# A change to a kernel

A Trainium2 kernel in raw Bass for eight cores. Each change is traced through the code before it is run; then its result is given, and at the end why.

## The inputs

From the reference program:

~~~python
kernel_name = 'mk_flamingo_gated_d1_seqx_r4_ea8c8d'
~~~

The reference program's inputs, by name, type and shape, before any split over the cores:

~~~text
x: float32 [8, 256, 1024]
ctx_4096: float32 [8, 256, 1024]
g_xattn: float32 [1]
g_ffn: float32 [1]
L0_ffn_rmsnorm_weight: float32 [1024]
L0_ffn_Wg: float32 [2752, 1024]
L0_ffn_Wu: float32 [2752, 1024]
L0_ffn_Wd: float32 [1024, 2752]
~~~

## The kernel

This version passes the check below. Parts that the changes do not touch are left out, as marked.

~~~python
import math
from contextlib import ExitStack
import concourse.bass as bass
from concourse import mybir
from concourse.alu_op_type import AluOpType as ALU
F32 = mybir.dt.float32
BF16 = mybir.dt.bfloat16
F16 = mybir.dt.float16
ACT = mybir.ActivationFunctionType
AX_X = mybir.AxisListType.X
AX_XY = mybir.AxisListType.XY
CORES = 8
P = 128
B, L, D, I = 8, 2 * P, 1024, 2752
HALF = D // 2
HEADS = HALF // P
NT = L // P
NK = D // P
NI = -(-I // P)
LAST = I - (NI - 1) * P
TOPK = int(2 * math.log(L))
MAGIC = 1.5 * 2.0 ** 23
HALF_MAGIC = 1536.0
LOW_MAGIC = MAGIC + 0x6600
QMAX = 127.0
TAKEN = -3.0e38
LN_EPS = 1e-5
RMS_EPS = 1e-6
assert 8 < TOPK < 16 and LAST == P // 2 and B == CORES
UNITS = NI + NK
WD_SLOTS = 3
SLOT_OF = [0, 1, 2, 3, 0, 1, 2, 3, 0, 1, 2, 3, 4, 5, 6, 7, 0, 1, 2, 3, 4, 5]
GU_SLOTS = 8
WD_ROOM = [0, 1, 2, 3, 4, 5, 6, 1]
WD_ROOMS = 7
WD_OVER = 8
WD_SPLIT = 14 * P
LAST_SPLIT = 7 * P
WT_SLOTS = 14
WDT_SLOTS = 6
WORK_BANKS = 4
T_SLOTS = 4
C_FWD = 0
C_FWDS = 2 * P
C_FWDU = 4 * P
C_INV = 6 * P
C_AGG = C_INV + 4 * P
C_SUM = C_AGG + 4 * P
C_IDENT = C_SUM + P
C_END = C_IDENT + P
T_FWD = 0
T_INV = 2 * P
T_IDENT = 6 * P
T_HELD = 7 * P
T_END = 9 * P
def dft_constants():
    import numpy as np
    t = np.arange(L, dtype=np.float64)[:, None]
    out = np.zeros((P, T_END), np.float64)
    for eo in range(2):
        f = (2 * np.arange(64) + eo)[None, :]
        re, im = np.cos(2 * np.pi * f * t / L), -np.sin(2 * np.pi * f * t / L)
        m = np.concatenate([re, im], axis=1)
        if eo == 0:
            m[:, 64] = np.cos(np.pi * t[:, 0])
        out[:, T_FWD + eo * P:T_FWD + (eo + 1) * P] = m[:P]
        out[P - 1, T_HELD + eo * P:T_HELD + (eo + 1) * P] = m[P - 1:].sum(axis=0)
        lag = np.arange(L)[None, :]
        c = 2 * np.cos(2 * np.pi * f.T * lag / L) / L
        s = 2 * np.sin(2 * np.pi * f.T * lag / L) / L
        inv_plain = np.concatenate([c, c], axis=0)
        inv_corr = np.concatenate([s, -s], axis=0)
        if eo == 0:
            inv_plain[0] = 1.0 / L
            inv_plain[64] = np.cos(np.pi * lag[0]) / L
            inv_corr[0] = 0.0
            inv_corr[64] = 0.0
        for kind, m in enumerate((inv_plain, inv_corr)):
            j = 2 * kind + eo
            out[:, T_INV + j * P:T_INV + (j + 1) * P] = m[:, :P]
    out[:, T_IDENT:T_IDENT + P] = np.eye(P)
    return out.astype(np.float32)
def rows(i):
    return P if i < NI - 1 else LAST
def tiles_of(u):
    if u < NI - 1:
        return [(0, NK), (NK, 2 * NK)]
    if u == NI - 1:
        return [(0, NK)]
    return [(a, min(a + NK, NI)) for a in range(0, NI, NK)]
Q_AFTER = 11
RMS_LOAD = 9
DOWN_LOAD = 20
TRANSPOSED = []
for _u in range(UNITS):
    if _u == Q_AFTER:
        TRANSPOSED += [("q", t) for t in range(NT)]
    TRANSPOSED += [(_u, n) for n in range(len(tiles_of(_u)))]
PAIRS = NK // 2
WEIGHTS_AT = (1, 4)
ABREAST = 2
POOL_ADDS = 2
ROWS_AT = 2
def _two(*names):
    return [name + (i,) for name in names for i in range(2)]
WORK = (_two(("k", 0), ("ks", 0), ("q", 0)) + [("corr", 0, 1), ("corr", 0, 0)]
        + _two(("k", 1), ("u", 0), ("q", 1), ("u", 1), ("wt", 0)) + [("wf", 0, i) for i in range(4)]
        + [("corr", 1, 1), ("corr", 1, 0)] + [("agg", 0, 0), ("agg", 0, 1)] + _two(("wt", 1),)
        + [("wf", 1, i) for i in range(4)] + [("agg", 1, 0), ("agg", 1, 1)] + [("s",), None]
        + [("gu", i) for i in range(NI)]
        + [("rows", 0), ("mx",), ("rb",)] + [("down", c) for c in range(ROWS_AT)]
        + [("rows", 1)] + [("down", c) for c in range(ROWS_AT, PAIRS)] + [("last",)])
def work_use(*name):
    at = WORK.index(name)
    return at % WORK_BANKS, sum(WORK[n] is not None for n in range(at % WORK_BANKS, at, WORK_BANKS))
def transposed_before(u, n):
    return TRANSPOSED.index((u, n))
SCALED = [18, 20, 22, 23, 24, 25, 26, 27, 28, 28, 28]
TRANSPOSED_BY = [14, 16, 18, 20, 21, 22, 23, 23, 23, 23, 24]
ROUNDED = [(0, 0, 4), (0, 4, 8), (0, 8, 14), (0, 14, NI), (1, 0, 12), (1, 12, NI)]
def split(u):
    return WD_SPLIT if u < UNITS - 1 else LAST_SPLIT
def rounded_before(u):
    return 2 * u if u < NI else 2 * NI - 1 + u - NI
def program(nc, io, out):
    ctx = ExitStack()
    with ctx:
        def sb(name, shape, dt=F32):
            return ctx.enter_context(nc.sbuf_tensor(name, shape, dt))
        def sem(name):
            return ctx.enter_context(nc.semaphore(name))
# ... lines 132 to 136 left out
        ident16 = sb("ident16", [P, P], F16)
        am = sb("am", [P, UNITS, 2])
        ws = sb("ws", [P, UNITS, 2])
        rw = sb("rw", [P, UNITS, 2])
        ram = sb("ram", [P, UNITS, 2])
        wsu_last = sb("wsu_last", [P, 1])
        gates = sb("gates", [P, 2])
# ... lines 144 to 150 left out
        Z = sb("Z", [P, HEADS])
# ... lines 152 to 157 left out
        REGION = 24 * D
        region = sb("region", [P, REGION])
        taken = [0]
        def part(n):
            taken[0] += n
            assert taken[0] <= REGION
            return region[:, taken[0] - n:taken[0]]
        def quarters(ap):
            return ap.rearrange("p (k e c) -> p k e c", k=2, e=2)
        def halves(ap):
            return ap.rearrange("p (e c) -> p e c", e=2)
        def heads(ap):
            return ap.rearrange("p (n l) -> p n l", n=HEADS)
        EXTRA_AT = (NI + 4) * L + NI * L // 2
        ck = part(2 * D).rearrange("p (t d) -> p t d", t=NT)
        KS_1, US_1, PT = (quarters(part(2 * D)) for _ in range(3))
        CR = heads(part(D))
# ... lines 175 to 178 left out
        R, W = (heads(part(D)) for _ in range(2))
        qf = halves(part(D))
        KS, US = [KS_0, KS_1], [US_0, US_1]
# ... lines 182 to 184 left out
        WT = halves(part(D))
        ODD = heads(part(HALF))
        taken[0] = 0
        GROUPS = [(0, 8), (8, 16), (16, 18)]
        hid = part((NI + 1 + len(GROUPS)) * L).rearrange("p (n l e) -> p n l e", l=L, e=2)
        q2_room = part(NI * L // 2)
        q2_pairs = q2_room.bitcast(BF16).rearrange("p (n l e) -> p n l e", l=L, e=2)
        wdT = part(WDT_SLOTS * NI * P // 2).bitcast(BF16).rearrange("p (s n d) -> p s n d", s=WDT_SLOTS, n=NI)
        more_raw = region[:, EXTRA_AT:EXTRA_AT + 4 * 2 * D]
        U_room = part(max(NT * D, I))
        U = U_room[:, 0:NT * D].rearrange("p (t d) -> p t d", t=NT)
        qT = part(NK * L // 2).bitcast(BF16).rearrange("p (k l) -> p k l", k=NK)
        gs = [part(2 * L).rearrange("p (i l) -> p i l", i=2) for _ in range(2)]
        mx, sbc = part(L), part(L)
        dg = part(L).rearrange("p (t k) -> p t k", t=NT)
        dg2 = part(L).rearrange("p (t k) -> p t k", t=NT)
        def hidden_unit(i):
            return hid[:, i // 2, :, i % 2]
        wsd_rows = const[:, 0:NK * P].rearrange("p (j d) -> p j d", j=NK)
        dgw = const[:, NK * P:2 * NK * P].rearrange("p (j d) -> p j d", j=NK)
        o = gs
        work = ctx.enter_context(nc.psum_tensor("work", [P, WORK_BANKS, 512], F32))
        slots = ctx.enter_context(nc.psum_tensor("slots", [P, T_SLOTS, NK, P], F16))
        fwd_in = sem("fwd_in")
        swapped_table_done = sem("swapped_table_done")
        held_table_copied = sem("held_table_copied")
        held_table_in = sem("held_table_in")
        agg_table_done = sem("agg_table_done")
        sum_table_zeroed = sem("sum_table_zeroed")
        const_in = sem("const_in")
        gate_in = sem("gate_in")
        rms_in = sem("rms_in")
        k_swapped = sem("k_swapped")
        u_swapped = [sem(f"u_swapped{h}") for h in range(2)]
        x_in = [[sem(f"x_in{t}_{c}") for c in range(2)] for t in range(NT)]
        ctx_in = [sem(f"ctx_in{h}") for h in range(2)]
        fold_done = [sem(f"fold_done{h}") for h in range(2)]
        gu_in = [sem(f"gu_in{n}") for n in range(GU_SLOTS)]
        wd_in = [sem(f"wd_in{n}") for n in range(WD_ROOMS)]
        wsu_in = sem("wsu_in")
        result_out = sem("result_out")
        bank_full = [sem(f"bank_full{n}") for n in range(WORK_BANKS)]
        bank_free = [sem(f"bank_free{n}") for n in range(WORK_BANKS)]
        slot_full, slot_free = sem("slot_full"), sem("slot_free")
        set_up = sem("set_up")
        gate_done = sem("gate_done")
        row_max_done = sem("row_max_done")
        row_scale_done = sem("row_scale_done")
        row_inverse_done = sem("row_inverse_done")
        max_inverse_done = sem("max_inverse_done")
        rounded_by_pool = sem("rounded_by_pool")
        rest_rounded = sem("rest_rounded")
        stats_done = sem("stats_done")
        mean_done = sem("mean_done")
        var_done = sem("var_done")
        rstd_done = sem("rstd_done")
        shift_done = sem("shift_done")
        queries_done = sem("queries_done")
        ident_done = sem("ident_done")
        products_done = sem("products_done")
        corr_done = sem("corr_done")
        top8_done = sem("top8_done")
        nmax_done = sem("nmax_done")
        taken8_done = sem("taken8_done")
        top16_done = sem("top16_done")
        pad_done = sem("pad_done")
        taken16_done = sem("taken16_done")
        exp_done = sem("exp_done")
        mask_done = sem("mask_done")
        inverse_sum_done = sem("inverse_sum_done")
        weights_done = sem("weights_done")
        key_prod_done = sem("key_prod_done")
        weighted_done = sem("weighted_done")
        held_prod_done = sem("held_prod_done")
        x1_done = sem("x1_done")
        stats2_done = sem("stats2_done")
        mean2_done = sem("mean2_done")
        var2_done = sem("var2_done")
        rstd2_done = sem("rstd2_done")
        centred_done = sem("centred_done")
        token_max_done = sem("token_max_done")
        rstd2_sq_done = sem("rstd2_sq_done")
        mean_sq_done = sem("mean_sq_done")
        mean_sq_eps_done = sem("mean_sq_eps_done")
        rms_root_done = sem("rms_root_done")
        norm_scale_done = sem("norm_scale_done")
# ... lines 271 to 285 left out
        hidden_scale_done = sem("hidden_scale_done")
        hidden_inverse_done = sem("hidden_inverse_done")
        out_scale_done = sem("out_scale_done")
        hidden_diag_done = sem("hidden_diag_done")
        hidden_scaled = sem("hidden_scaled")
        hidden_rounded = sem("hidden_rounded")
        row_diag_done = sem("row_diag_done")
        down_scaled = sem("down_scaled")
        out_done = sem("out_done")
        last_hidden_done = sem("last_hidden_done")
        ident = const[:, C_IDENT:C_END]
        def table(first, j):
            return const[:, first + j * P:first + (j + 1) * P]
        def agg_table(j):
            return table(C_INV, j) if j < 2 else table(C_AGG, j)
        def low(ap):
            return ap.bitcast(F16).rearrange("p (n two) -> p n two", two=2)[:, :, 0]
        def raw_gu(u):
            at, n = SLOT_OF[u] % 4 * 2 * D, 2 if u < NI - 1 else 1
            room = raw if SLOT_OF[u] < 4 else more_raw
            return room[:, at:at + n * D].rearrange("p (g d) -> p g d", g=n)
        wT_room = wT[:, WD_OVER:WT_SLOTS].rearrange("p s g k d -> p (s g k d)").bitcast(F32)
        def raw_wd(j):
            room = WD_ROOM[j]
            if room == 0:
                return q2_room[:, 0:I]
            if room == 1:
                return U_room[:, 0:I]
            if room > 4:
                at = (room - 5) * I
                return wT_room[:, at:at + I]
            at = (room - 2) * I
            return raw[:, at:at + I]
        def raw_range(u):
            if u < NI:
                at = SLOT_OF[u] * 2 * D
                return at, at + (2 * D if u < NI - 1 else D)
            at = (WD_ROOM[u - NI] - 2) * I
            return at, at + I
        def raw_before(u):
            a0, a1 = raw_range(u)
            if u == NI + 1:
                return TRANSPOSED.index(("q", NT - 1)) + 1
            if u < NI:
                over = [v for v in range(u) if SLOT_OF[v] == SLOT_OF[u]]
            elif 2 <= WD_ROOM[u - NI] <= 4:
                over = [v for v in range(NI) if SLOT_OF[v] < 4 and raw_range(v)[0] < a1 and a0 < raw_range(v)[1]]
            else:
                over = [v for v in range(NI, u) if WD_ROOM[v - NI] == WD_ROOM[u - NI]]
            return transposed_before(over[-1], len(tiles_of(over[-1])) - 1) + 1 if over else 0
        def loads_before(u):
            if u < NI:
                return sum(1 for v in range(u) if SLOT_OF[v] == SLOT_OF[u])
            return WD_ROOM[:u - NI].count(WD_ROOM[u - NI])
        def full(eng, *name):
            b, n = work_use(*name)
            eng.wait_ge(bank_full[b], n + 1)
            return work[:, b, :]
        def freed(*name):
            return bank_free[work_use(*name)[0]]
        def wait_emptied(eng, *name):
            b, n = work_use(*name)
            eng.wait_ge(bank_free[b], n + 1)
        x_d = io["x"].rearrange("(t p) d -> p t d", p=P)
        c_d = io["ctx"].rearrange("(t p) d -> p t d", p=P)
        wd_d = io["wd"].rearrange("(j p) i -> j p i", p=P)
        out_d = out.rearrange("(t p) d -> p t d", p=P)
        block = ctx.enter_context(nc.Block())
        @block.sync
        def _(sp):
            def load(u):
                if raw_before(u):
                    sp.wait_ge(slot_full, raw_before(u))
                if u < NI and SLOT_OF[u] >= 4 and not loads_before(u):
                    full(sp, "agg", 0, 1)
                if u < NI - 1:
                    sp.dma_start(raw_gu(u), io["wgu"][u]).then_inc(gu_in[SLOT_OF[u]], 16)
                elif u == NI - 1:
                    sp.dma_start(raw_gu(u)[:, 0, :], io["wgu_last"]).then_inc(gu_in[SLOT_OF[u]], 16)
                else:
                    j = u - NI
                    if WD_ROOM[j] == 0:
                        full(sp, "agg", 1, 1)
                    if WD_ROOM[j] > 4:
                        full(sp, "gu", WT_SLOTS - 1)
                    sp.dma_start(raw_wd(j), wd_d[j]).then_inc(wd_in[WD_ROOM[j]], 16)
            def swap_held(h):
                for i in range(2):
                    wait_emptied(sp, "u", h, i)
                last = ck[P - 1:P, 1, h * HALF:(h + 1) * HALF]
                for dst, src in ((US[h][64:P, 1], US[h][0:64, 0]), (US[h][1:64, 1], US[h][65:P, 0]),
                                 (US[h][0:1, 1, 1], US[h][64:65, 0, 1]),
                                 (US[h][0:1, 1, 0], last)):
                    sp.dma_start(dst, src).then_inc(u_swapped[h], 16)
            for h in range(2):
                c = slice(h * HALF, (h + 1) * HALF)
                sp.dma_start(ck[:, :, c], c_d[:, :, c]).then_inc(ctx_in[h], 16)
                if h == 0:
                    sp.dma_start(const[:, C_FWD:C_FWDS], io["const"][:, T_FWD:T_INV]).then_inc(fwd_in, 16)
                    for t in range(NT):
                        for half in range(2):
                            d = slice(half * HALF, (half + 1) * HALF)
                            sp.dma_start(xl[:, t, d], x_d[:, t, d]).then_inc(x_in[t][half], 16)
                    load(0)
                    load(1)
                    for at, first, end in ((C_IDENT, T_IDENT, T_HELD), (C_INV, T_INV, T_IDENT)):
                        sp.dma_start(const[:, at:at + end - first], io["const"][:, first:end]).then_inc(const_in, 16)
                    sp.wait_ge(held_table_copied, 1)
                    sp.dma_start(const[P - 1:P, C_FWDU:C_INV], io["const"][P - 1:P, T_HELD:T_END]).then_inc(held_table_in, 16)
            for n, name in enumerate(("g_x", "g_f")):
                sp.dma_start(gates[:, n:n + 1], io[name].partition_broadcast(P)).then_inc(gate_in, 16)
            for u in range(2, RMS_LOAD):
                load(u)
                if u == 4:
                    swap_held(0)
            swap_held(1)
            sp.wait_ge(u_swapped[1], 64)
            sp.dma_start(w_rms, io["w_rms"].partition_broadcast(P)).then_inc(rms_in, 16)
            for u in [*range(RMS_LOAD, DOWN_LOAD), NI, *range(DOWN_LOAD, NI), *range(NI + 1, UNITS)]:
                load(u)
                if u == NI + 3:
                    sp.wait_ge(row_scale_done, NI)
                    sp.dma_start(wsu_last[0:LAST, :], ws[LAST:P, NI - 1, 0:1]).then_inc(wsu_in, 16)
            tiles = [(j, 0, NT) for j in range(PAIRS - 1)] + [(PAIRS - 1, t, t + 1) for t in range(NT)]
            for n, (j, t0, t1) in enumerate(tiles):
                sp.wait_ge(out_done, n + 1)
                c = slice(j * 2 * P, (j + 1) * 2 * P)
                sp.dma_start(out_d[:, t0:t1, c], xl[:, t0:t1, c]).then_inc(result_out, 16)
            sp.wait_ge(result_out, 16 * len(tiles))
        @block.gpsimd
        def _(pool):
            done = [0]
            def weights(end):
                for u in range(done[0], end):
                    n = 2 if u < NI - 1 else 1
                    pool.wait_ge(max_inverse_done, u + 1)
                    pool.tensor_scalar(rw[:, u, 0:n], ram[:, u, 0:n], QMAX, 1.0e8, ALU.mult, ALU.min).then_inc(row_inverse_done, 1)
                    pool.tensor_scalar(ws[:, u, 0:n], am[:, u, 0:n], 1.0 / QMAX, 1e-8, ALU.mult, ALU.max).then_inc(row_scale_done, 1)
                    pool.wait_ge(row_inverse_done, u + 1)
                    if u < NI:
                        for g in range(2 if u < NI - 1 else 1):
                            pool.tensor_scalar(raw_gu(u)[:, g, :], raw_gu(u)[:, g, :], rw[:, u, g:g + 1], LOW_MAGIC,
                                               ALU.mult, ALU.add).then_inc(rounded_by_pool, 1)
                    else:
                        t = raw_wd(u - NI)[:, 0:split(u)]
                        pool.tensor_scalar(t, t, rw[:, u, 0:1], LOW_MAGIC, ALU.mult, ALU.add).then_inc(rounded_by_pool, 1)
                done[0] = max(end, done[0])
            def fold_second():
                c = slice(HALF, D)
                pool.wait_ge(ctx_in[1], 16)
                for dst, src, reader in ((kf, ck[:, :, c], "ks"), (qf, qn, "q")):
                    if reader == "q":
                        pool.wait_ge(queries_done, 4)
                    full(pool, reader, 0, 1)
                    pool.tensor_tensor(dst[:, 0, :], src[:, 0, :], src[:, 1, :], ALU.add).then_inc(fold_done[1], 1)
                    pool.tensor_tensor(dst[:, 1, :], src[:, 0, :], src[:, 1, :], ALU.subtract).then_inc(fold_done[1], 1)
            def products():
                full(pool, "corr", 0, 0)
                for i in range(2):
                    wait_emptied(pool, "q", 1, i)
                for n in range(2):
                    if n == 0:
                        for i in range(2):
                            wait_emptied(pool, "k", 1, i)
                    else:
                        pool.wait_ge(k_swapped, 32)
                    pool.tensor_tensor(PT[:, n], q_1, KS[1][:, n], ALU.mult).then_inc(products_done, 1)
            def key_products(h):
                for i in range(2):
                    wait_emptied(pool, "wf", h, i)
                for k in range(2):
                    pool.tensor_tensor(KS[h][:, k], KS[h][:, k], WS[h], ALU.mult).then_inc(key_prod_done, 1)
            def held_products(h):
                for k in range(2):
                    pool.wait_ge(weighted_done, 2 * h + k + 1)
                    pool.tensor_tensor(US[h][:, k], US[h][:, k], WS[h], ALU.mult).then_inc(held_prod_done, 1)
# ... lines 462 to 474 left out
            key_products(0)
            held_products(0)
            weights(8)
            key_products(1)
            held_products(1)
            weights(Q_AFTER)
            pool.wait_ge(var2_done, NT)
            pool.tensor_tensor(rstd2, veps2, minus_half[:, :], ALU.pow).then_inc(rstd2_done, 1)
            pool.wait_ge(x1_done, 4)
            pool.memset(hidden_unit(NI - 1), 0.0).then_inc(last_zeroed, 1)
            pool.wait_ge(mean_sq_eps_done, 1)
            pool.tensor_tensor(r2, ms2, minus_half[:, :], ALU.pow).then_inc(rms_root_done, 1)
            weights(Q_AFTER)
            for p in range(NI // 2 - 1):
                weights(SCALED[p - 1] if p else Q_AFTER + 5)
                for i in (2 * p, 2 * p + 1):
                    wait_emptied(pool, "gu", i)
                    pool.wait_ge(silu_done, i + 1)
                    pool.tensor_tensor(hidden_unit(i), hidden_unit(i), gs[p % 2][:, i % 2, :], ALU.mult).then_inc(hidden_done, 1)
            weights(SCALED[-1])
            weights(UNITS)
            for j in range(POOL_ADDS):
                pool.wait_ge(down_scaled, 2 * (j + 1))
                c = slice(j * 2 * P, (j + 1) * 2 * P)
                pool.tensor_tensor(xl[:, :, c], xl[:, :, c], o[j % 2][:, :, :], ALU.add).then_inc(out_done, 1)
        @block.scalar
        def _(act):
            done = [0]
            def empty_slot(at, out_ap, src):
                act.wait_ge(slot_full, at + 1)
                act.activation(out_ap, src, ACT.Copy, bias=-HALF_MAGIC).then_inc(slot_free, 1)
            def weights(end):
                for u in range(done[0], end):
                    if WT_SLOTS <= u < NI:
                        b, n = work_use("gu", u - WT_SLOTS)
                        act.wait_ge(bank_full[b], n + 1)
                    j = u - NI
                    if j >= WDT_SLOTS:
                        b, n = work_use("down", (j - WDT_SLOTS) // 2)
                        act.wait_ge(bank_full[b], n + 1)
                    for n, (b0, b1) in enumerate(tiles_of(u)):
                        at = transposed_before(u, n)
                        dst = wT[:, u % WT_SLOTS, n] if u < NI else wdT[:, j % WDT_SLOTS, b0:b1, :]
                        empty_slot(at, dst, slots[:, at % T_SLOTS, 0:b1 - b0, :])
                done[0] = max(end, done[0])
            rounded = [NI]
            def round_down(end):
                for u in range(rounded[0], end):
                    act.wait_ge(row_inverse_done, u + 1)
                    t = raw_wd(u - NI)[:, split(u):I]
                    act.activation(t, t, ACT.Copy, bias=LOW_MAGIC, scale=rw[:, u, 0:1]).then_inc(rest_rounded, 1)
                rounded[0] = max(end, rounded[0])
            def normalise_second():
                act.wait_ge(fold_done[0], 4)
                for t in range(NT):
                    act.activation(qn[:, t, :], xl[:, t, HALF:D], ACT.Identity,
                                   bias=nmr[:, t:t + 1], scale=rstd[:, t:t + 1]).then_inc(queries_done, 1)
            def empty(out_ap, *name):
                act.activation(out_ap, full(act, *name), ACT.Copy).then_inc(freed(*name), 1)
            def keys(h):
                for i in range(2):
                    empty(KS[h][:, 0, i, :], "k", h, i)
                if h == 0:
                    for i in range(2):
                        empty(KS[h][:, 1, i, :], "ks", h, i)
            def swap_keys():
                for i in range(2):
                    wait_emptied(act, "k", 1, i)
                for to in (0, 64):
                    act.dma_start(KS[1][to:to + 64, 1], KS[1][64 - to:P - to, 0]).then_inc(k_swapped, 16)
            def held(h):
                for i in range(2):
                    empty(US[h][:, 0, i, :], "u", h, i)
            def odd(h):
                if h == 1:
                    act.wait_ge(corr_done, 2)
                act.activation(ODD[:, :, :], heads(full(act, "corr", h, 1)), ACT.Copy).then_inc(freed("corr", h, 1), 1)
            def exponents(h):
                act.wait_ge(nmax_done, h + 1)
                if h == 1:
                    full(act, "wt", 0, 1)
                for n in range(HEADS):
                    act.activation(W[:, n, :], CR[:, n, :], ACT.Exp, bias=nmax[:, n:n + 1]).then_inc(exp_done, 1)
            def normalise_weights(h):
                act.wait_ge(inverse_sum_done, h + 1)
                for n in range(HEADS):
                    act.activation(W[:, n, :], W[:, n, :], ACT.Copy, scale=rz[:, n:n + 1]).then_inc(weights_done, 1)
            def weight_spectra(h, step):
                if step == 0:
                    if h == 1:
                        full(act, "wf", 0, 3)
                    for i in range(2):
                        empty(WT[:, i, :], "wt", h, i)
                else:
                    for i in range(2):
                        empty(WS[h][:, i, :], "wf", h, i)
# ... lines 571 to 573 left out
            for half in range(2):
                act.activation(swapped[:, :, half, :], forward[:, :, 1 - half, :], ACT.Copy).then_inc(swapped_table_done, 1)
            act.activation(const[:, C_FWDU:C_INV], const[:, C_FWD:C_FWDS], ACT.Copy).then_inc(held_table_copied, 1)
            keys(0)
            normalise_second()
            act.wait_ge(const_in, 32)
            act.activation(ident16[:, :], ident, ACT.Copy).then_inc(ident_done, 1)
            act.activation(const[:, C_AGG + 2 * P:C_SUM], const[:, C_INV + 2 * P:C_AGG], ACT.Copy,
                           scale=-1.0).then_inc(agg_table_done, 1)
            act.wait_ge(gate_in, 32)
# ... lines 584 to 607 left out
            for t in range(NT):
                act.activation(U[:, t, :], U[:, t, :], ACT.Copy, bias=LOW_MAGIC, scale=sc[:, t:t + 1]).then_inc(tokens_rounded, 1)
            act.wait_ge(token_scale_done, 1)
            for t in range(NT):
                act.activation(dg[:, t, :], ident, ACT.Copy, scale=s[:, t:t + 1]).then_inc(token_diag_done, 1)
            for t in range(NT):
                at = transposed_before("q", t)
                empty_slot(at, qT[:, :, t * P:(t + 1) * P], slots[:, at % T_SLOTS])
            act.activation(sbc, full(act, "s")[:, 0:L], ACT.Copy).then_inc(freed("s"), 1)
            def down_scale(j):
                act.wait_ge(row_scale_done, NI + j + 1)
                act.activation(dgw[:, j, :], ident, ACT.Copy, scale=ws[:, NI + j, 0:1]).then_inc(row_diag_done, 1)
            for p in range(NI // 2):
                weights((done[0] + TRANSPOSED_BY[p]) // 2)
                for i in (2 * p, 2 * p + 1):
# ... lines 623 to 626 left out
                    if p < NI // 2 - 1:
                        b = work_use("gu", i)[0]
                        act.activation(hidden_unit(i), work[:, b, L:2 * L], ACT.Copy,
                                       scale=ws[:, i, 1:2]).then_inc(freed("gu", i), 1)
                if p == NI // 2 - 2:
# ... lines 632 to 640 left out
            def down_rows(n):
                empty(wsd_rows[:, n * NK // 2:(n + 1) * NK // 2, :], "rows", n)
            down_rows(0)
            weights(SCALED[-1])
            round_down(UNITS - 1)
            for j in range(NK // 2, NK):
                down_scale(j)
            weights(UNITS)
            down_rows(1)
        @block.vector
        def _(dve):
            done = [0]
            def link(ins, s_, n):
                ins.then_inc(s_, 1)
                dve.wait_ge(s_, n)
            def largest_rows(u):
                if u < NI:
                    dve.wait_ge(gu_in[SLOT_OF[u]], 16 * (loads_before(u) + 1))
                    src = raw_gu(u)
                else:
                    j = u - NI
                    dve.wait_ge(wd_in[WD_ROOM[j]], 16 * (loads_before(u) + 1))
                    src = raw_wd(j)
                n = 2 if u < NI - 1 else 1
                dve.tensor_reduce(am[:, u, 0:n], src, AX_X, ALU.max, apply_absolute_value=True).then_inc(row_max_done, 1)
            def inverse_maxima(u):
                n = 2 if u < NI - 1 else 1
                dve.wait_ge(row_max_done, u + 1)
                dve.reciprocal(ram[:, u, 0:n], am[:, u, 0:n]).then_inc(max_inverse_done, 1)
            def weights(end):
                for u in range(done[0], end):
                    largest_rows(u)
                    inverse_maxima(u)
                done[0] = max(end, done[0])
            def fold(dst, src, n):
                dve.tensor_tensor(dst[:, n, :], src[:, 0, :], src[:, 1, :],
                                  (ALU.add, ALU.subtract)[n]).then_inc(fold_done[0], 1)
            def products():
                for i in range(2):
                    full(dve, "q", 0, i)
                b = work_use("q", 0, 0)[0]
                queries = work[:, b:b + 2, :]
                for n in range(2):
                    for i in range(2):
                        wait_emptied(dve, ("k", "ks")[n], 0, i)
                    dve.tensor_tensor(PT[:, n], queries, KS[0][:, n], ALU.mult).then_inc(products_done, 1)
                dve.wait_ge(products_done, 2)
                for i in range(2):
                    dve.sem_inc(freed("q", 0, i), 1)
            def correlations(h):
                even = heads(full(dve, "corr", h, 0))
                wait_emptied(dve, "corr", h, 1)
                if h == 1:
                    dve.wait_ge(exp_done, HEADS)
                dve.tensor_tensor(CR[:, :, 0:P], even, ODD[:, :, :], ALU.add).then_inc(corr_done, 1)
                dve.tensor_tensor(CR[:, :, P:L], even, ODD[:, :, :], ALU.subtract).then_inc(corr_done, 1)
                dve.wait_ge(corr_done, 2 * (h + 1))
                dve.sem_inc(freed("corr", h, 0), 1)
# ... lines 699 to 715 left out
            def keep(h):
                for n in range(HEADS):
                    dve.wait_ge(taken16_done, HEADS * h + n + 1)
                    dve.wait_ge(exp_done, HEADS * h + n + 1)
                    dve.scalar_tensor_tensor(out=W[:, n, :], in0=R[:, n, :], scalar=-1.0e38, in1=W[:, n, :],
                                             op0=ALU.is_lt, op1=ALU.mult, accum_out=Z[:, n:n + 1]).then_inc(mask_done, 1)
                dve.wait_ge(mask_done, HEADS * (h + 1))
                if h == 1:
                    dve.wait_ge(weights_done, HEADS)
                dve.reciprocal(rz[:, :], Z[:, :]).then_inc(inverse_sum_done, 1)
            def weighted(h):
                dve.wait_ge(u_swapped[h], 64)
                for i in (2, 3):
                    full(dve, "wf", h, i)
                b = work_use("wf", h, 2)[0]
                spectrum = work[:, b:b + 2, :]
                for k in range(2):
                    dve.tensor_tensor(S1[h][:, k], US[h][:, k], spectrum, ALU.mult).then_inc(weighted_done, 1)
                dve.wait_ge(weighted_done, 2 * (h + 1))
                for i in (2, 3):
                    dve.sem_inc(freed("wf", h, i), 1)
            def residual(h, t):
                c = slice(h * HALF, (h + 1) * HALF)
                dve.wait_ge(gate_done, 1)
                dve.scalar_tensor_tensor(out=xl[:, t, c], in0=full(dve, "agg", h, t), scalar=tanhs[:, 0:1],
                                         in1=xl[:, t, c], op0=ALU.mult, op1=ALU.add).then_inc(x1_done, 1)
                dve.wait_ge(x1_done, 2 * h + t + 1)
                dve.sem_inc(freed("agg", h, t), 1)
                dve.bn_stats(bn[:, 1, t, h, :], xl[:, t, c]).then_inc(stats2_done, 1)
# ... lines 745 to 783 left out
            def normalised(t):
                dve.wait_ge(stats2_done, NT + t + 1)
                dve.bn_aggr(mv2[:, t, :], bn[:, 1, t, :, :]).then_inc(mean2_done, 1)
                dve.wait_ge(mean2_done, t + 1)
                dve.tensor_scalar(veps2[:, t:t + 1], mv2[:, t, 1:2], LN_EPS, None, ALU.add).then_inc(var2_done, 1)
                dve.scalar_tensor_tensor(out=U[:, t, :], in0=xl[:, t, :], scalar=mv2[:, t, 0:1], in1=w_rms,
                                         op0=ALU.subtract, op1=ALU.mult).then_inc(centred_done, 1)
            def largest_token(t):
                dve.wait_ge(centred_done, t + 1)
                dve.tensor_reduce(amx[:, t:t + 1], U[:, t, :], AX_X, ALU.max, apply_absolute_value=True).then_inc(token_max_done, 1)
# ... lines 794 to 813 left out
            def gate(p):
                for i in (2 * p, 2 * p + 1):
                    full(dve, "gu", i)
                if p == 0:
                    wait_emptied(dve, "s")
                if p >= 2:
                    dve.wait_ge(hidden_done, 2 * (p - 1))
                b = work_use("gu", 2 * p)[0]
                dve.tensor_tensor(gs[p % 2][:, :, :], work[:, b:b + 2, 0:L],
                                  sbc.unsqueeze(1).broadcast_to([P, 2, L]), ALU.mult).then_inc(gate_scaled, 1)
            def last_gate(i):
                n, p = rows(i), i // 2
                bank = full(dve, "gu", i)
                dve.wait_ge(hidden_done, 2 * (p - 1))
                dve.tensor_tensor(gs[p % 2][0:n, i % 2, :], bank[0:n, 0:L], sbc[0:n, :], ALU.mult).then_inc(gate_scaled, 1)
            def hidden(i):
                n, p = rows(i), i // 2
                if i == NI - 1:
                    dve.wait_ge(wsu_in, 16)
                    dve.wait_ge(last_zeroed, 1)
                scale = ws[0:n, i, 1:2] if i < NI - 1 else wsu_last[0:n, :]
                dve.wait_ge(silu_done, i + 1)
                b = work_use("gu", i)[0]
                dve.scalar_tensor_tensor(out=hidden_unit(i)[0:n], in0=work[0:n, b, L:2 * L], scalar=scale,
                                         in1=gs[p % 2][0:n, i % 2, :], op0=ALU.mult, op1=ALU.mult).then_inc(last_hidden_done, 1)
            def largest_of_group(p):
                for g, (g0, g1) in enumerate(GROUPS):
                    if g1 == 2 * p:
                        dve.wait_ge(hidden_done, g1)
                        dve.tensor_reduce(hidden_unit(NI + 1 + g), hid[:, g0 // 2:g1 // 2].rearrange("p n l e -> p l n e"),
                                          AX_XY, ALU.max,
                                          apply_absolute_value=True).then_inc(group_done, 1)
            for p in range(NI // 2 - 1):
                gate(p)
                weights(SCALED[p])
                largest_of_group(p)
            last_gate(NI - 2)
            last_gate(NI - 1)
            dve.wait_ge(hidden_done, NI - 2)
            dve.wait_ge(group_done, len(GROUPS))
            dve.tensor_reduce(hidden_unit(NI), hid[:, NI // 2 - 2:NI // 2 + 2:3].rearrange("p n l e -> p l n e"), AX_XY,
                              ALU.max, apply_absolute_value=True).then_inc(groups_joined, 1)
            hidden(NI - 2)
            hidden(NI - 1)
            dve.wait_ge(last_hidden_done, 2)
            for i in (NI - 2, NI - 1):
                dve.sem_inc(freed("gu", i), 1)
            dve.wait_ge(groups_joined, 1)
            dve.tensor_reduce(mx, hid[:, NI // 2 - 1:NI // 2 + 1].rearrange("p n l e -> p l n e"), AX_XY, ALU.max,
                              apply_absolute_value=True).then_inc(hidden_max_done, 1)
            dve.wait_ge(scale_127_done, 1)
            bank = full(dve, "mx")
            link(dve.tensor_reduce(hm, bank[:, 0:L].rearrange("p (t k) -> p t k", t=NT), AX_X, ALU.max), token_hidden_max_done, 1)
            dve.sem_inc(freed("mx"), 1)
            for t in range(NT):
                dve.tensor_scalar(s2[:, t:t + 1], hm[:, t:t + 1], s_127[:, t:t + 1], 1e-8, ALU.mult,
                                  ALU.max).then_inc(hidden_scale_done, 1)
            dve.wait_ge(hidden_scale_done, NT)
            link(dve.reciprocal(rs2, s2), hidden_inverse_done, 1)
            for t in range(NT):
                dve.tensor_scalar(dg2[:, t, :], ident, rs2[:, t:t + 1], s[:, t:t + 1], ALU.mult,
                                  ALU.mult).then_inc(hidden_diag_done, 1)
            link(dve.tensor_scalar(s2g, s2, tanhs[:, 1:2], None, ALU.mult), out_scale_done, 1)
            scales = full(dve, "rb")[:, 0:L]
            for n, (t, g0, g1) in enumerate(ROUNDED):
                c = slice(t * P, (t + 1) * P)
                part_of = hid[:, g0 // 2:g1 // 2, c].rearrange("p n l e -> p n (l e)")
                both = hid[:, g0 // 2:g1 // 2, c]
                dve.tensor_tensor(both, both, scales[:, c].unsqueeze(1).unsqueeze(3).broadcast_to([P, (g1 - g0) // 2, P, 2]),
                                  ALU.mult).then_inc(hidden_scaled, 1)
                dve.wait_ge(hidden_scaled, n + 1)
                if n == len(ROUNDED) - 1:
                    dve.sem_inc(freed("rb"), 1)
                dve.tensor_scalar(q2_pairs[:, g0 // 2:g1 // 2, c].rearrange("p n l e -> p n (l e)"), part_of, MAGIC, -MAGIC, ALU.add, ALU.add).then_inc(hidden_rounded, 1)
            def scale_down(j, t, bank):
                dve.scalar_tensor_tensor(out=o[j % 2][:, t, :], in0=bank[:, t * 2 * P:(t + 1) * 2 * P],
                                         scalar=s2g[:, t:t + 1], in1=wsd_rows[:, 2 * j:2 * j + 2, :].rearrange("p j d -> p (j d)"),
                                         op0=ALU.mult, op1=ALU.mult).then_inc(down_scaled, 1)
            def add(j, t0, t1):
                c = slice(j * 2 * P, (j + 1) * 2 * P)
                dve.tensor_tensor(xl[:, t0:t1, c], xl[:, t0:t1, c], o[j % 2][:, t0:t1, :], ALU.add).then_inc(out_done, 1)
            weights(UNITS)
            t = raw_wd(NK - 1)[:, LAST_SPLIT:I]
            dve.wait_ge(row_inverse_done, UNITS)
            dve.wait_ge(rest_rounded, NK - 1)
            dve.tensor_scalar(t, t, rw[:, UNITS - 1, 0:1], LOW_MAGIC, ALU.mult, ALU.add).then_inc(rest_rounded, 1)
            for j in range(PAIRS - 1):
                bank = full(dve, "down", j)
                wait_emptied(dve, "rows", 2 * j // PAIRS)
                if j >= 2:
                    dve.wait_ge(out_done, j - 1)
                for t in range(NT):
                    scale_down(j, t, bank)
                dve.wait_ge(down_scaled, 2 * (j + 1))
                dve.sem_inc(freed("down", j), 1)
                if j >= POOL_ADDS:
                    dve.wait_ge(out_done, j)
                    add(j, 0, NT)
            dve.wait_ge(out_done, PAIRS - 2)
            for t, name in enumerate((("down", PAIRS - 1), ("last",))):
                scale_down(PAIRS - 1, t, full(dve, *name))
                dve.wait_ge(down_scaled, 2 * PAIRS - 1 + t)
                add(PAIRS - 1, t, t + 1)
        @block.tensor
        def _(pe):
            done = [0]
            def use(*name):
                b, n = work_use(*name)
                if n:
                    pe.wait_ge(bank_free[b], n)
                return work[:, b, :]
            def filled(mm, *name):
                mm.then_inc(bank_full[work_use(*name)[0]], 1)
            def slot(u, n):
                at = transposed_before(u, n)
                if at >= T_SLOTS:
                    pe.wait_ge(slot_free, at - T_SLOTS + 1)
                return slots[:, at % T_SLOTS]
            def weights(end):
                for u in range(done[0], end):
                    for n, (b0, b1) in enumerate(tiles_of(u)):
                        dst = slot(u, n)
                        for blk in range(b0, b1):
                            if u < NI:
                                if blk == b0:
                                    pe.wait_ge(rounded_by_pool, rounded_before(u) + n + 1)
                                src = raw_gu(u)[:, n, (blk - b0) * P:(blk - b0 + 1) * P]
                                mm = pe.transpose(dst[:, blk - b0, :], low(src), ident16[:, :])
                            else:
                                if blk == 0:
                                    pe.wait_ge(rounded_by_pool, rounded_before(u) + 1)
                                if blk == split(u) // P:
                                    pe.wait_ge(rest_rounded, u - NI + 1)
                                r = rows(blk)
                                mm = pe.transpose(dst[0:r, blk - b0, :], low(raw_wd(u - NI)[:, blk * P:blk * P + r]),
                                                  ident16[:, :])
                        mm.then_inc(slot_full, 1)
                done[0] = max(end, done[0])
            def spectrum(name, first, src, h):
                for i in range(2):
                    filled(pe.matmul(use(name, h, i), table(first, i), src[:, i, :], start=True, stop=True), name, h, i)
            def spectra(h):
                pe.wait_ge(fold_done[h], 2)
                spectrum("k", C_FWD, kf, h)
                if h == 0:
                    pe.wait_ge(swapped_table_done, 2)
                    spectrum("ks", C_FWDS, kf, h)
                else:
                    held(0)
                pe.wait_ge(fold_done[h], 4)
                spectrum("q", C_FWD, qf, h)
            def held(h):
                pe.wait_ge(held_table_in, 16)
                last = ck[:, 1, h * HALF:(h + 1) * HALF].unsqueeze(1).broadcast_to([P, 2, HALF])
                spectrum("u", C_FWDU, last, h)
            def correlations(h):
                pe.wait_ge(products_done, 2 * (h + 1))
                for eo in (1, 0):
                    bank = heads(use("corr", h, eo))
                    for n in range(HEADS):
                        for kind in range(2):
                            mm = pe.matmul(bank[:, n, :], PT[:, kind, eo, n * P:(n + 1) * P], table(C_INV, 2 * kind + eo),
                                           start=(kind == 0), stop=(kind == 1))
                    filled(mm, "corr", h, eo)
            def weight_transposes(h):
                pe.wait_ge(weights_done, HEADS * (h + 1))
                for half in range(2):
                    bank = use("wt", h, half)
                    for n in range(HEADS):
                        mm = pe.transpose(bank[:, n * P:(n + 1) * P], W[:, n, half * P:(half + 1) * P], ident)
                    filled(mm, "wt", h, half)
            def weight_spectra(h):
                for i in range(4):
                    if i % 2 == 0:
                        wait_emptied(pe, "wt", h, i // 2)
                    filled(pe.matmul(use("wf", h, i), table(C_FWD, i % 2), WT[:, i // 2, :], start=True, stop=True),
                           "wf", h, i)
# ... lines 991 to 1030 left out
            for t in range(NT):
                dst = slot("q", t)
                pe.wait_ge(tokens_rounded, t + 1)
                for k in range(NK):
                    mm = pe.transpose(dst[:, k, :], low(U[:, t, k * P:(k + 1) * P]), ident16[:, :])
                mm.then_inc(slot_full, 1)
            pe.wait_ge(token_diag_done, 2)
            filled(pe.matmul(use("s")[:, 0:L], ones[:, :], dg[:, :, :], start=True, stop=True), "s")
            def gate_up(i):
                n = rows(i)
                bank = use("gu", i)
                last = transposed_before(i, len(tiles_of(i)) - 1)
                pe.wait_ge(slot_free, max(last, transposed_before("q", NT - 1)) + 1)
                for g in range(2):
# ... lines 1045 to 1047 left out
                        else:
                            w = wT[:, i % WT_SLOTS, 0, k, g * LAST:(g + 1) * LAST]
                        mm = pe.matmul(bank[0:n, g * L:(g + 1) * L], w, qT[:, k, :], start=(k == 0), stop=(k == NK - 1))
                filled(mm, "gu", i)
            weights(Q_AFTER + 2)
            for i in range(NI):
                gate_up(i)
                weights(TRANSPOSED_BY[i // 2] if i % 2 else (done[0] + TRANSPOSED_BY[i // 2]) // 2)
            def down_scales(n):
                pe.wait_ge(row_diag_done, (n + 1) * NK // 2)
                filled(pe.matmul(use("rows", n), ones[:, :], dgw[:, n * NK // 2:(n + 1) * NK // 2, :],
                                 start=True, stop=True), "rows", n)
            down_scales(0)
            weights(TRANSPOSED_BY[-1] + 1)
            bank = use("mx")
            pe.wait_ge(hidden_max_done, 1)
            for t in range(NT):
                mm = pe.transpose(bank[:, t * P:(t + 1) * P], mx[:, t * P:(t + 1) * P], ident)
            filled(mm, "mx")
            weights(NI + 2 * ABREAST)
            pe.wait_ge(hidden_diag_done, 2)
            filled(pe.matmul(use("rb")[:, 0:L], ones[:, :], dg2[:, :, :], start=True, stop=True), "rb")
            def down(c, t, i0=0, i1=NI):
                b, _ = work_use("down", c) if (c, t) != (PAIRS - 1, NT - 1) else work_use("last")
                at = 2 * c % WDT_SLOTS
                for i in range(i0, i1):
                    n = rows(i)
                    mm = pe.matmul(work[:, b, t * 2 * P:(t + 1) * 2 * P], q2_pairs[0:n, i // 2, t * P:(t + 1) * P, i % 2],
                                   wdT[0:n, at:at + 2, i, :], start=(i == 0), stop=(i == NI - 1))
                return mm
            def down_pair_there(c):
                use("down", c)
                u = NI + 2 * c + 1
                pe.wait_ge(slot_free, transposed_before(u, len(tiles_of(u)) - 1) + 1)
            weights(NI + 2 * ABREAST)
            for n, (t, i0, i1) in enumerate(ROUNDED):
                if n in WEIGHTS_AT:
                    weights(NI + 2 * ABREAST + 1 + WEIGHTS_AT.index(n))
                pe.wait_ge(hidden_rounded, n + 1)
                for c in range(ABREAST):
                    if n == 0:
                        down_pair_there(c)
                    mm = down(c, t, i0, i1)
                    if n == len(ROUNDED) - 1:
                        filled(mm, "down", c)
            for c in range(ABREAST, PAIRS):
                down_pair_there(c)
                for t in range(NT):
                    if (c, t) == (PAIRS - 1, NT - 1):
                        filled(mm, "down", c)
                        use("last")
                    mm = down(c, t)
                    if (c, t) == (ABREAST, 0):
                        weights(UNITS)
                        down_scales(1)
                filled(mm, *(("down", c) if c < PAIRS - 1 else ("last",)))
INPUTS = {"x": "x", "ctx": "ctx_4096", "g_x": "g_xattn", "g_f": "g_ffn", "w_rms": "L0_ffn_rmsnorm_weight",
          "wd": "L0_ffn_Wd"}
def kernel(**inputs):
    import numpy as np
    import concourse.bacc as bacc
    from concourse.bass_utils import run_bass_kernel_spmd
    nc = bacc.Bacc("TRN2", target_bir_lowering=False, num_devices=CORES)
    arrays = {k: np.ascontiguousarray(inputs[name]) for k, name in INPUTS.items()}
    gate, up = inputs["L0_ffn_Wg"], inputs["L0_ffn_Wu"]
    whole = (NI - 1) * P
    arrays["wgu"] = np.ascontiguousarray(
# ... lines 1115 to 1120 left out
    io = {k[3:]: nc.dram_tensor(k, a.shape, mybir.dt.from_np(a.dtype), kind="ExternalInput").ap()
          for k, a in maps[0].items()}
    out = nc.dram_tensor("out", (L, D), F32, kind="ExternalOutput").ap()
# ... lines 1124 to 1127 left out
~~~

## The check

Each version is built for the chip and then run in the instruction-level simulator with its race detector on. The run must end, and the outputs must be finite and agree with the reference within bounds. A version can fail by a data race, a semaphore race, a deadlock, NaN or inf, wrong values, a read of memory that it has not written, or a refusal by the build. The simulator fills memory that was never written with NaN and refuses most reads of bytes that still belong to an earlier tile.

## Change 1, to the kernel above

~~~diff
--- before.py
+++ after.py
@@ -38,6 +38,7 @@
 LAST_SPLIT = 7 * P
 WT_SLOTS = 14
 WDT_SLOTS = 6
+TURNED_BY_DMA = (NI, NI + 1)
 WORK_BANKS = 4
 T_SLOTS = 4
 C_FWD = 0
@@ -95,7 +96,8 @@
 for _u in range(UNITS):
     if _u == Q_AFTER:
         TRANSPOSED += [("q", t) for t in range(NT)]
-    TRANSPOSED += [(_u, n) for n in range(len(tiles_of(_u)))]
+    if _u not in TURNED_BY_DMA:
+        TRANSPOSED += [(_u, n) for n in range(len(tiles_of(_u)))]
 PAIRS = NK // 2
 WEIGHTS_AT = (1, 4)
 ABREAST = 2
@@ -222,6 +224,7 @@
         gu_in = [sem(f"gu_in{n}") for n in range(GU_SLOTS)]
         wd_in = [sem(f"wd_in{n}") for n in range(WD_ROOMS)]
         wsu_in = sem("wsu_in")
+        wd_turned = [sem(f"wd_turned{n}") for n in range(len(TURNED_BY_DMA))]
         result_out = sem("result_out")
         bank_full = [sem(f"bank_full{n}") for n in range(WORK_BANKS)]
         bank_free = [sem(f"bank_free{n}") for n in range(WORK_BANKS)]
@@ -234,6 +237,7 @@
         max_inverse_done = sem("max_inverse_done")
         rounded_by_pool = sem("rounded_by_pool")
         rest_rounded = sem("rest_rounded")
+        narrowed = sem("narrowed")
         stats_done = sem("stats_done")
         mean_done = sem("mean_done")
         var_done = sem("var_done")
@@ -316,6 +320,8 @@
                 return wT_room[:, at:at + I]
             at = (room - 2) * I
             return raw[:, at:at + I]
+        def narrow_wd(j):
+            return raw_wd(j).bitcast(BF16)[:, 0:NI * P]
         def raw_range(u):
             if u < NI:
                 at = SLOT_OF[u] * 2 * D
@@ -331,7 +337,7 @@
             elif 2 <= WD_ROOM[u - NI] <= 4:
                 over = [v for v in range(NI) if SLOT_OF[v] < 4 and raw_range(v)[0] < a1 and a0 < raw_range(v)[1]]
             else:
-                over = [v for v in range(NI, u) if WD_ROOM[v - NI] == WD_ROOM[u - NI]]
+                over = [v for v in range(NI, u) if v not in TURNED_BY_DMA and WD_ROOM[v - NI] == WD_ROOM[u - NI]]
             return transposed_before(over[-1], len(tiles_of(over[-1])) - 1) + 1 if over else 0
         def loads_before(u):
             if u < NI:
@@ -402,6 +408,11 @@
             sp.wait_ge(u_swapped[1], 64)
             sp.dma_start(w_rms, io["w_rms"].partition_broadcast(P)).then_inc(rms_in, 16)
             for u in [*range(RMS_LOAD, DOWN_LOAD), NI, *range(DOWN_LOAD, NI), *range(NI + 1, UNITS)]:
+                if u == UNITS - 1:
+                    for n, v in enumerate(TURNED_BY_DMA):
+                        sp.wait_ge(narrowed, n + 1)
+                        sp.dma_start_transpose(wdT[:, v - NI, :, :], narrow_wd(v - NI)).then_inc(wd_turned[n], 16)
+                    sp.wait_ge(wd_turned[-1], 16)
                 load(u)
                 if u == NI + 3:
                     sp.wait_ge(row_scale_done, NI)
@@ -505,6 +516,9 @@
                 act.activation(out_ap, src, ACT.Copy, bias=-HALF_MAGIC).then_inc(slot_free, 1)
             def weights(end):
                 for u in range(done[0], end):
+                    if u in TURNED_BY_DMA:
+                        narrow_down(u)
+                        continue
                     if WT_SLOTS <= u < NI:
                         b, n = work_use("gu", u - WT_SLOTS)
                         act.wait_ge(bank_full[b], n + 1)
@@ -517,6 +531,11 @@
                         dst = wT[:, u % WT_SLOTS, n] if u < NI else wdT[:, j % WDT_SLOTS, b0:b1, :]
                         empty_slot(at, dst, slots[:, at % T_SLOTS, 0:b1 - b0, :])
                 done[0] = max(end, done[0])
+            def narrow_down(u):
+                act.wait_ge(rounded_by_pool, rounded_before(u) + 1)
+                act.wait_ge(rest_rounded, u - NI + 1)
+                act.activation(raw_wd(u - NI).bitcast(BF16)[:, 0:I], low(raw_wd(u - NI)), ACT.Copy,
+                               bias=-HALF_MAGIC).then_inc(narrowed, 1)
             rounded = [NI]
             def round_down(end):
                 for u in range(rounded[0], end):
@@ -874,6 +893,7 @@
                 dve.tensor_scalar(dg2[:, t, :], ident, rs2[:, t:t + 1], s[:, t:t + 1], ALU.mult,
                                   ALU.mult).then_inc(hidden_diag_done, 1)
             link(dve.tensor_scalar(s2g, s2, tanhs[:, 1:2], None, ALU.mult), out_scale_done, 1)
+            dve.wait_ge(wd_turned[0], 16)
             scales = full(dve, "rb")[:, 0:L]
             for n, (t, g0, g1) in enumerate(ROUNDED):
                 c = slice(t * P, (t + 1) * P)
@@ -931,6 +951,8 @@
                 return slots[:, at % T_SLOTS]
             def weights(end):
                 for u in range(done[0], end):
+                    if u in TURNED_BY_DMA:
+                        continue
                     for n, (b0, b1) in enumerate(tiles_of(u)):
                         dst = slot(u, n)
                         for blk in range(b0, b1):
@@ -1078,6 +1100,10 @@
             def down_pair_there(c):
                 use("down", c)
                 u = NI + 2 * c + 1
+                if u in TURNED_BY_DMA:
+                    for turned in wd_turned:
+                        pe.wait_ge(turned, 16)
+                    return
                 pe.wait_ge(slot_free, transposed_before(u, len(tiles_of(u)) - 1) + 1)
             weights(NI + 2 * ABREAST)
             for n, (t, i0, i1) in enumerate(ROUNDED):
~~~

### Trace

1. Hunks in order.
 - `TURNED_BY_DMA = (22, 23)`: NI = 22, UNITS = 30, I = 2752, LAST = 64.
 - `TRANSPOSED` loses the tiles of units 22 and 23, so later slot numbers shift.
 - New semaphores are `wd_turned[0..1]` and `narrowed`.
 - `narrow_wd(j)` is a BF16 view, columns 0:2816, of the raw room.
 - `raw_before` drops 22 and 23 from `over`.
 - SP, before `load(29)`: two transposing DMAs into `wdT[:, 0]` and `wdT[:, 1]`, then a wait.
 - ACT `weights` calls `narrow_down` for 22 and 23.
 - DVE waits `wd_turned[0]` before writing `q2_pairs`.
 - PE skips 22 and 23, and `down_pair_there(0)` waits on both `wd_turned`.

2. Slot numbering. Units 0..20 give 42 tiles, unit 21 gives 1 and q gives 2, so 45 tiles precede unit 24. Its tiles are 45, 46 and 47. PE waits `slot_free` 42, 43 and 44, all met by emptying units up to 21. ACT empties `slots[:, at % T_SLOTS]` with the same `transposed_before`. Unit 25 starts at 48 and waits 45. Both sides skip the same units, so `slot_full` and `slot_free` stay in step.

3. Does anything still call `TRANSPOSED.index` for 22 or 23, which would raise? `raw_before(23)` uses ("q", 1). Units 24..26 use `v in range(NI)`. For 27 and 28 `over` is empty. For 29 it was [23] and is now [], giving 0. `down_pair_there` handles u = 23 by early return and reaches 25, 27 and 29 otherwise. `gate_up` uses i < 22. No printed call is left.

4. `raw_before(29)` is now 0 while room 1 still holds unit 23. Who protects it? SP runs `sp.wait_ge(wd_turned[-1], 16)` immediately before `load(29)`. That full count means the second DMA has landed and so has read its source. The earlier readers and writers of unit 23 are DVE's maximum, Pool's rounding, ACT's `round_down` and the narrowing, and they lead to `narrowed` = 2, which SP waited for. `wd_in[1]` goes 16 to 32 with the first load long consumed.

5. ACT narrowing. `act.wait_ge(rounded_by_pool, rounded_before(u) + 1)`: `rounded_before(22)` = 43, so 44; for 23 it is 45. Pool makes 2·21 + 1 = 43 increments before unit 22, so 44 is unit 22's. `rest_rounded` is waited at 1 and 2. These are ACT's own increments; is ACT waiting for something it issues later? The calls to `round_down` in the loop are left out. However, in the passing code ACT's emptying of unit 22 waited for tile 1 (blocks 8..15), and PE stopped at block 14 on `rest_rounded` ≥ 1. ACT therefore already issued that rounding before reaching this point, and likewise for 23. No new self-wait appears.

6. In-place narrowing. Input element i is at byte 4i and output at byte 2i, on the same tensor. An ascending stream writes only bytes below those still to be read: element i's write ends at 2i+2, while the next read is at 4i+4. The low half 0x6600 + q is fp16 1536 + q; the bias −1536 gives integers within ±127, exact in BF16. SBUF writes in BF16 are legal for ACT.

7. The view's tail. The activation writes BF16 columns 0:2752, while the DMA reads 0:2816. Columns 2752..2815 are words 1376..1407 of the raw room, loaded and rounded earlier, so written. The halves are about 0x66xx and 0x4B40, finite. They land in partitions 64..127 of block 21; PE reads `wdT[0:n, at:at + 2, i, :]` with n = 64 there. Harmless. 2816 < 5504, so the slice is in bounds.

8. Destination overlap. `EXTRA_AT` = 26·256 + 2816 = 9472 words, exactly the start of `wdT`. Slots 0 and 1 of `wdT` cover words 0..2815 of `more_raw`, where unit 20 sits at 0..2047 and unit 21 at 2048..3071. Can the first DMA overwrite them before PE transposes them? ACT's `weights` goes through 20 and 21 before 22, and `act.wait_ge(slot_full, at + 1)` for unit 21 follows PE's transposes. `narrowed` comes after that on ACT, and SP waits for it. The chain PE, ACT, SP is complete.

9. Source room 0 is `q2_room`, later overwritten by `q2_pairs`. Formerly PE's transposes preceded "rb"; now `dve.wait_ge(wd_turned[0], 16)` stands before the first write. That wait also covers the narrowing, which precedes the DMA.

10. Readers of `wdT[0:2]`. PE's first `down` runs after `down_pair_there(0)`, which waits for both semaphores at 16. The rewrite of slots 0 and 1 by units 28 and 29 on ACT waits for "down", 0 to be full, which follows those PE waits. DMA write, PE reads and ACT write are all ordered.

11. Deadlock. SP issues loads up to 28 (28 waits "gu", 13), then waits `narrowed` 1 and 2. ACT reaches unit 23 at latest in `weights(SCALED[-1])`, after `down_rows(0)`, filled by PE before "mx". DVE needs only units up to 27 in its gate loop; unit 29 is asked for in `weights(UNITS)` after the rounding. Its wait on `wd_turned[0]` needs neither unit 28's scaling nor 29's load. ACT's `round_down(UNITS - 1)` needs DVE's later maxima, but comes after the narrowing. PE at `down_pair_there(0)` waits only for SP and ACT. PE's transposes for 25, from its second tile, and 26 need slots freed by ACT's `weights(28)`, and ACT narrows 23 before it frees them. No cycle.

12. Legality of the transposing DMA. It is issued from SP, 2-byte on both sides, 128 source partitions, SBUF destination, no cast. The Trainium skill's DMA page asks for HWDGE, a 2-byte dtype, partitions in multiples of 16 and 32-byte alignment. Relative offsets are 37888 and 43520 bytes for the destinations, 26624 and 71680 for the sources, all multiples of 32; the region's base is in unseen lines. The destination is [128, 22, 128] for a [128, 2816] source. The needed mapping is out[p, n, d] = in[d, 128n + p], the natural block form, but the Trainium skill does not say how the builder treats a 3-D output. This remains the uncertain point.

13. Two transposes on one stream. The corruption warning concerns different streams; both are on SP, and ACT's only printed DMAs are plain copies. Each has its own semaphore, so one's partial counts cannot satisfy the other's wait.

14. Weighing. No printed line shows a fault. The riskiest new access is the DMA write to `wdT[:, 0:2]` over units 20 and 21, closed by ACT's `slot_full` wait before `narrowed`. Next are the reuse of room 1, closed by `sp.wait_ge(wd_turned[-1], 16)`, and `q2_room`, closed by DVE's new wait. The residual risk is the builder's handling of the 3-D transposed output or the in-place operand. The forecast is a pass.

Verdict before the run: it passes the check (chance of passing: 79 in 100).

### Result

The version passed the check.

## Why change 1 passed

A near version failed with a data race:

~~~text
RaceCondition: Single-core race (core 0)
WRITE(region) without proper synchronization with prior op READ(region) that updates wd_turned0 to 16, but this WRITE only waited on wd_turned0 >= 0. The prior op is SDMA packets on HWDGE queue of SP (qSPDynamicHW) engines 0,1,2,3,4,5,6,7,8,9,10,11,12,13,14,15 (#51 on engine 0).
Prior Instruction I-136 :  SP DmaTransposeAnt wait:S[narrowed]>=1 out=[dt.bfloat16@region_set+18944:[[49152, 128], [128, 22], [1, 128]]] in=[dt.bfloat16@region_set+13312:[[49152, 128], [1, 2816]]] tile_src_rows=16 tile_src_cols=128  update:S[wd_turned0]+=16
[cut]
~~~

From that version to this one:

~~~diff
--- before.py
+++ after.py
@@ -894,4 +894,5 @@
                                   ALU.mult).then_inc(hidden_diag_done, 1)
             link(dve.tensor_scalar(s2g, s2, tanhs[:, 1:2], None, ALU.mult), out_scale_done, 1)
+            dve.wait_ge(wd_turned[0], 16)
             scales = full(dve, "rb")[:, 0:L]
             for n, (t, g0, g1) in enumerate(ROUNDED):
~~~

The change could most easily have broken in room 0. `raw_wd(0)` is `q2_room`, and the DVE later writes it as `q2_pairs`.

Before the change, PE transposed unit NI out of that room before it filled "rb". The DVE's `full(dve, "rb")` therefore also ordered its write after those reads. Now PE skips the unit with `continue`, and the last reader is the SP DMA `sp.dma_start_transpose(wdT[:, v - NI, :, :], narrow_wd(v - NI))`. "rb" says nothing about that DMA. The new `dve.wait_ge(wd_turned[0], 16)` stands before the first rounding loop. It makes the write wait for the DMA's full count.

The near version differs by exactly this line. Its message reports a WRITE(region) that "only waited on wd_turned0 >= 0" after I-136's read of `region_set+13312`. That offset counts bf16 elements, so it is word 6656, which is 26 · 256, the start of `q2_room`. The writer's id is cut, so that it is the `q2_pairs` write is likely, from the address and the added line.

The rule comes from the message and the Trainium skill's DMA page: only the full 16 means that a DMA is finished. The same message shows the transposing DMA being built and executed with the 3-D output.

On a chip. No chip run of this version is shown, and a pass in the simulator leaves that open.

The trace in hindsight. The forecast was right. Step 9 decided it: it names the lost PE-before-"rb" order and the new DVE wait, although step 14 ranks another access as riskier. Step 11 is false where it says "PE at `down_pair_there(0)` waits only for SP and ACT". `use("down", 0)` also waits for bank 1, last used by ("gu", 21) and freed by the DVE, and `hidden_rounded` from the DVE is waited for just before. Both DVE increments depend on nothing later in PE, so no cycle follows. The result settles step 12's doubt about the 3-D output for the build and simulator. Step 5 worked around left-out `round_down` calls by inference from the passing kernel.

To carry over. When a DMA replaces an engine as the last reader of a reused buffer, check that the next writer waits for that DMA's full completion count, because a wait that followed the old reader no longer covers it.
